# A change to a kernel

A Trainium2 kernel in raw Bass. Each change is traced through the code before it is run; then its result is given, and at the end why.

## The inputs

From the reference program:

~~~python
kernel_name = 'mk_sandwich_d1_jaxref_r4_8cb6d6'
_drawn_inputs = setup_inputs
def setup_inputs(seed: int=0):
    np.random.seed(seed)
    _w = jnp.asarray
    def _L0_attn_setup():
        import jax, jax.numpy as jnp
        import numpy as np
        B, S, H, NH, MRP = (4, 256, 256, 16, 64)
        DK = H // NH
        VOCAB = 2 * MRP + 1
        def _rel_idx(seq_len):
            r = jnp.arange(seq_len)
            dist = r[None, :] - r[:, None]
            return jnp.clip(dist, -MRP, MRP) + MRP
        key = jax.random.key(seed)
        ks = jax.random.split(key, 12)
        sc = 1.0 / np.sqrt(H)
        inp = {'x': jax.random.normal(ks[0], (B, S, H), jnp.float32), 'mask': jnp.ones((B, S), jnp.int32), 'Wq': jax.random.normal(ks[1], (H, H), jnp.float32) * sc, 'bq': jnp.zeros((H,), jnp.float32), 'Wk': jax.random.normal(ks[2], (H, H), jnp.float32) * sc, 'bk': jnp.zeros((H,), jnp.float32), 'Wv': jax.random.normal(ks[3], (H, H), jnp.float32) * sc, 'bv': jnp.zeros((H,), jnp.float32), 'Wo': jax.random.normal(ks[4], (H, H), jnp.float32) * sc, 'bo': jnp.zeros((H,), jnp.float32), 'embK': jax.random.normal(ks[5], (VOCAB, DK), jnp.float32), 'embV': jax.random.normal(ks[6], (VOCAB, DK), jnp.float32)}
        return inp
    _L0_attn_in = _L0_attn_setup()
    def _L0_ffn_setup():
        import jax, jax.numpy as jnp
        import numpy as np
        THRESH_FACTOR = 0.7
        def ternary_quantize(w):
            delta = THRESH_FACTOR * jnp.mean(jnp.abs(w))
            return jnp.where(w > delta, 1.0, jnp.where(w < -delta, -1.0, 0.0)).astype(w.dtype)
        key = jax.random.key(seed)
        k1, k2, k3 = jax.random.split(key, 3)
        B, S, D_IN, D_OUT = (8, 1024, 256, 256)
        inp = {'input': jax.random.normal(k1, (B, S, D_IN), dtype=jnp.float32), 'weight': jax.random.normal(k2, (D_OUT, D_IN), dtype=jnp.float32) * (1.0 / np.sqrt(D_IN)), 'alpha': jnp.ones((1,), dtype=jnp.float32), 'bias': jax.random.normal(k3, (D_OUT,), dtype=jnp.float32) * (1.0 / np.sqrt(D_IN))}
        return inp
    _L0_ffn_in = _L0_ffn_setup()
    _d = {'L0_attn_x': _L0_attn_in['x'], 'L0_attn_mask': _L0_attn_in['mask'], 'L0_attn_Wq': _L0_attn_in['Wq'], 'L0_attn_bq': _L0_attn_in['bq'], 'L0_attn_Wk': _L0_attn_in['Wk'], 'L0_attn_bk': _L0_attn_in['bk'], 'L0_attn_Wv': _L0_attn_in['Wv'], 'L0_attn_bv': _L0_attn_in['bv'], 'L0_attn_Wo': _L0_attn_in['Wo'], 'L0_attn_bo': _L0_attn_in['bo'], 'L0_attn_embK': _L0_attn_in['embK'], 'L0_attn_embV': _L0_attn_in['embV'], 'L0_ffn_weight': _L0_ffn_in['weight'], 'L0_ffn_alpha': _L0_ffn_in['alpha'], 'L0_ffn_bias': _L0_ffn_in['bias']}
    _x0 = _d['L0_attn_x']
    _d['L0_attn_x'] = jax.random.normal(jax.random.fold_in(jax.random.key(seed), 1), (8, 1024, 256), dtype=_x0.dtype)
    del _x0
    return _d
def setup_inputs(seed=0):
    import zlib
    import numpy as np
    out = dict(_drawn_inputs(seed))
    spreads = {'L0_attn_bq': (0.0, 0.1),
     'L0_attn_bk': (0.0, 0.8),
     'L0_attn_bv': (0.0, 0.1),
     'L0_attn_bo': (0.0, 0.1)}
    factors = {'L0_ffn_bias': 8.0}
    for name, (base, spread) in spreads.items():
        noise = np.random.default_rng([zlib.crc32(name.encode()), seed]).standard_normal(out[name].shape)
        drawn = base * np.exp(spread * noise) if base else spread * noise
        out[name] = jnp.asarray(drawn.astype(out[name].dtype))
    for name, factor in factors.items():
        out[name] = (out[name] * factor).astype(out[name].dtype)
    return out
~~~

## The kernel

This version passes the check below. Parts that the changes do not touch are left out, as marked.

~~~python
from contextlib import ExitStack
import numpy as np
import concourse.bass as bass
from concourse import mybir
F32 = mybir.dt.float32
BF16 = mybir.dt.bfloat16
I32 = mybir.dt.int32
ALU = mybir.AluOpType
ACT = mybir.ActivationFunctionType
AX = mybir.AxisListType
P = 128
B, S, H = 8, 1024, 256
NH, D, MRP = 16, 16, 64
VOCAB = 2 * MRP + 1
T = S // P
G = 2
HG = NH // G
STEPS = B * G * T
QPARTS = (0, 0, 0, 1, 1, 2)
KPARTS = (1, 0, 2, 0, 1, 0)
NB = len(QPARTS)
SPLIT = NB * D
FAR = SPLIT + 3
ROWS = FAR + 2
QDROWS = SPLIT + 6
CHUNK = 2
NCHUNK = T // CHUNK
CT = CHUNK * P
WIN = 2 * P
# ... lines 30 to 43 stand in the diff
    def up(self, n):
        self.value += n
        return (self, self.value)
class Queue:
    def __init__(self, done):
        self.items, self.done, self.seen = [], done, {}
    def wait(self, after):
        for sem, value in after:
            if self.seen.get(sem, 0) < value:
                self.seen[sem] = value
                self.items.append(lambda e, s=sem.handle, v=value: e.wait_ge(s, v))
    def do(self, f, after=(), signal=True):
        self.wait(after)
        if signal:
            tok = self.done.up(1)
            self.items.append(lambda e: f(e).then_inc(self.done.handle, 1))
            return tok
        self.items.append(f)
        return None
    def dma(self, out, in_, sem, after=()):
        self.wait(after)
        tok = sem.up(16)
        self.items.append(lambda e: e.dma_start(out, in_).then_inc(sem.handle, 16))
        return tok
    def run(self, engine):
# ... lines 69 to 78 stand in the diff
    for c in range(0, S, HALF):
        k = (c + first) % S
        side = "L" if k < P * t else "C" if k < P * t + P else "R"
        if runs and c % 512 and runs[-1][3] == side and runs[-1][1] + runs[-1][2] == k:
            runs[-1][2] += HALF
        else:
            runs.append([c, k, HALF, side])
# ... lines 86 to 92 stand in the diff
        def sb(name, shape, dt=F32):
            return ctx.enter_context(nc.sbuf_tensor(name, shape, dt))
        def ps(name, cols):
            return ctx.enter_context(nc.psum_tensor(name, [P, cols], F32))
        def sem(name):
            return Sem(ctx.enter_context(nc.semaphore(name)))
        scores = ps("scores", S)
        logitsT = [ps(f"logitsT{i}", 512) for i in range(3)]
# ... lines 101 to 107 stand in the diff
        bo, bf = sb("bo", [P, H]), sb("bf", [P, H])
        alpha = sb("alpha", [P, 1])
        relmask, relsum = sb("relmask", [P, QG]), sb("relsum", [P, D])
        headmask, kfar = sb("headmask", [P, HG]), sb("kfar", [P, 2])
        farw = sb("farw", [P, 2, HG])
        partmask = sb("partmask", [SPLIT, 3])
        embk6 = sb("embk6", [SPLIT, VOCAB])
        bandtab = [sb(f"bandtab{i}", [SPLIT, PW], BF16) for i in range(2)]
        reltab = sb("reltab", [P, WIN, D])
        relbase = sb("relbase", [P, 2, D])
        small = sb("small", [P, 8])
        ks = [sb(f"ks{i}", [ROWS, HG, S], BF16) for i in range(2)]
        qs = [sb(f"qs{i}", [ROWS, 2, HG, P], BF16) for i in range(QRING)]
# ... lines 121 to 136 stand in the diff
        xnT = sb("xnT", [P, 2, CT])
        qf = sb("qf", [P, G, CT])
# ... lines 139 to 150 stand in the diff
        rs = [sb(f"rs{i}", [P, 4, CHUNK]) for i in range(4)]
        qd = [nc.dram_tensor(f"qd{i}", [G, QDROWS, HG, S], BF16).ap() for i in range(2)]
        kd = [nc.dram_tensor(f"kd{i}", [G, SPLIT, HG, S], BF16).ap() for i in range(2)]
        BROW = HALF + PW + P
        bs = [nc.dram_tensor(f"bs{i}", [HG, P, BROW], F32) for i in range(2)]
        nmd = [nc.dram_tensor(f"nmd{i}", [HG, 2, P], BF16) for i in range(2)]
        PE = Queue(sem("pe_done"))
        DVE = Queue(sem("dve_done"))
        ACTQ = Queue(sem("act_done"))
        POOL = Queue(sem("pool_done"))
        SP = Queue(sem("sp_done"))
        s_const, s_zero, s_x = sem("s_const"), sem("s_zero"), sem("s_x")
        s_chunk = {w: [[sem(f"s_{w}{i}_{c}") for c in range(NCHUNK)] for i in range(2)] for w in ("qd", "far", "kd")}
        s_ks = [[sem(f"s_ks{i}_{c}") for c in range(NCHUNK)] for i in range(2)]
        s_q = [sem(f"s_q{i}") for i in range(QRING)]
        s_nmw, s_nm = [sem(f"s_nmw{i}") for i in range(2)], [sem(f"s_nm{i}") for i in range(2)]
        s_bw, s_br = [sem(f"s_bw{i}") for i in range(2)], [sem(f"s_br{i}") for i in range(BRING)]
        s_xt, s_out = [sem(f"s_xt{i}") for i in range(2)], [sem(f"s_out{i}") for i in range(2)]
        def load(dst, src):
            return SP.dma(dst, src, s_const)
        for t_, n in ((wq, "WqT"), (wk, "WkT"), (wv, "WvT"), (wo, "WoT"), (wf, "WfT")):
            load(t_[:], a[n].rearrange("(i p) o -> p i o", p=P))
        for t_, n in ((ident, "ident"), (bq, "bq"), (bk, "bk"), (relmask, "relmask"), (relsum, "relsum"),
                      (headmask, "headmask"), (kfar, "kfar"), (partmask, "partmask"), (embk6, "embk6")):
            load(t_[:], a[n])
        for t_, n in ((vb_raw, "bv"), (bo[:], "bo"), (bf[:], "bf"), (alpha[:], "alpha")):
            load(t_, a[n].partition_broadcast(P))
        load(vbase[:], a["efarV"].partition_broadcast(P))
# ... lines 179 to 192 stand in the diff
            DVE.do(lambda e, t_=t_: e.memset(t_[SPLIT:ROWS, :, :], 1.0))
        v_ones = DVE.do(lambda e: e.memset(oacc[:], 0.0))
        reltab_ready = None
        for i, (n0, n1) in enumerate(((0, HALF + P), (HALF + P, WIN))):
            reltab_ready = POOL.do(lambda e, i=i, n0=n0, n1=n1: e.tensor_tensor(
                reltab[:, n0:n1, :], reltab[:, n0:n1, :],
                relbase[:, i:i + 1, :].broadcast_to([P, n1 - n0, D]), ALU.subtract), [consts])
        vbase_ready = None
        for i in range(2):
            vbase_ready = POOL.do(lambda e, i=i: e.tensor_tensor(vbase[:, i, :], vbase[:, i, :], vb_raw, ALU.add),
                                  [consts])
# ... lines 204 to 210 stand in the diff
                bt_f[0:SPLIT, c:c + n], embk6[:, r:r + n], embk6[:, base:base + 1], None, ALU.subtract),
                [consts, (DVE.done, DVE.done.value)])
            if c == 0:
                continue
            for part in range(3):
                prev = DVE.do(lambda e, tab=tab: e.tensor_copy(qp[0][0:SPLIT, 0, 0:PW], bt_f[0:SPLIT, 0:PW]), [prev])
                keep = bandtab[tab]
                if part == 0:
                    prev = DVE.do(lambda e, k=keep: e.tensor_scalar(
                        bt_p[0:SPLIT, 0:PW], qp[0][0:SPLIT, 0, 0:PW], partmask[:, 0:1], None, ALU.mult), [prev])
                else:
                    prev = DVE.do(lambda e, i=part: e.scalar_tensor_tensor(
                        bt_p[0:SPLIT, 0:PW], qp[0][0:SPLIT, 0, 0:PW], partmask[:, i:i + 1],
                        bt_p[0:SPLIT, 0:PW], ALU.mult, ALU.add), [prev])
                prev = DVE.do(lambda e: e.tensor_tensor(bt_f[0:SPLIT, 0:PW], bt_f[0:SPLIT, 0:PW],
# ... lines 226 to 233 stand in the diff
        for i in range(2):
            DVE.do(lambda e, i=i: e.tensor_scalar(above[:], wf[:, i, :], small[:, 1:2], None, ALU.is_gt), [prev])
            prev = DVE.do(lambda e, i=i: e.tensor_scalar(below[:], wf[:, i, :], small[:, 2:3], None, ALU.is_lt), [prev])
            prev = DVE.do(lambda e, i=i: e.tensor_tensor(above[:], above[:], below[:], ALU.subtract), [prev])
            wf_ready = prev = DVE.do(lambda e, i=i: e.tensor_scalar(wf[:, i, :], above[:], alpha[:, 0:1], None, ALU.mult), [prev])
        bank = {"n": 0, "free": [wf_ready, v_ones]}
        def small_bank():
            i = bank["n"] % 2
            bank["n"] += 1
            return i, misc[i], bank["free"][i]
        def freed(i, tok):
            bank["free"][i] = tok
        ln_used = [[] for _ in range(4)]
        def inv_std(k, srcs, after):
            n = len(srcs)
            r = rs[k]
            for i, s_ in enumerate(srcs):
                prev = DVE.do(lambda e, s_=s_, i=i: e.bn_stats(stats[k][:, i, :], s_), after + ln_used[k])
            for i in range(n):
                prev = DVE.do(lambda e, i=i: e.bn_aggr(mv[k][:, i, :], stats[k][:, i, :]), [prev])
            prev = DVE.do(lambda e: e.tensor_scalar(r[:, 0, 0:n], mv[k][:, 0:n, 1], EPS, None, ALU.add), [prev])
            v, h_, y, w_ = (r[:, j, 0:n] for j in range(4))
            POOL.do(lambda e: e.tensor_scalar(h_, v, -0.5, None, ALU.mult), [prev])
            prev = POOL.do(lambda e: e.tensor_scalar(y.bitcast(I32), v.bitcast(I32), -0.5, float(0x5f3759df),
                                                     ALU.mult, ALU.add))
            for _ in range(3):
                prev = POOL.do(lambda e: e.tensor_tensor(w_, y, y, ALU.mult), [prev])
                prev = POOL.do(lambda e: e.tensor_tensor(w_, w_, h_, ALU.mult), [prev])
                prev = POOL.do(lambda e: e.tensor_scalar(w_, w_, 1.5, None, ALU.add), [prev])
                prev = POOL.do(lambda e: e.tensor_tensor(y, y, w_, ALU.mult), [prev])
            return prev
        def normed(q, k, i, dst, src, after):
            tok = q.do(lambda e: e.tensor_scalar(dst, src, mv[k][:, i, 0:1], rs[k][:, 2, i:i + 1],
                                                 ALU.subtract, ALU.mult), after)
            ln_used[k] = [tok]
            return tok
# ... lines 270 to 382 left out
        tok = {}
        def get(*key):
            return [tok[key]] if key in tok else []
        def load_k(n):
            b, g = divmod(n, G)
            for c in range(NCHUNK):
                k_loaded[n, c] = SP.dma(ks[n % 2][0:SPLIT, :, c * CT:(c + 1) * CT], kd[b % 2][g, :, :, c * CT:(c + 1) * CT],
                                        s_ks[n % 2][c], chunk_written[b, c] + [v_ones] + get("st_done", (n - 1) * T - 1))
        def load_q(s):
            n, t = divmod(s, T)
            b, g = divmod(n, G)
            i = s % QRING
            after = chunk_written[b, t // CHUNK] + get("st_done", s - QRING)
            src = qd[b % 2][g]
            for side in range(2):
                SP.dma(qs[i][0:SPLIT, side], src[0:SPLIT, :, t * P:(t + 1) * P], s_q[i], after)
                q_loaded[s] = SP.dma(qs[i][SPLIT:FAR, side],
                                     bass.AP(src.tensor, src.offset + (SPLIT + side) * HG * S + t * P,
                                             [[2 * HG * S, 3], [S, HG], [1, P]]), s_q[i], after)
        def band_raw(s, pair):
            i = s % QRING
            i_, m, free = small_bank()
            for j in range(2):
                h = 2 * pair + j
                for half in range(2):
                    mm = PE.do(lambda e, h=h, j=j, half=half, m=m: e.matmul(
                        m[HALF * half:HALF * (half + 1), j * PW:(j + 1) * PW],
                        ql[i][0:SPLIT, h, HALF * half:HALF * (half + 1)], bandtab[half][:], start=True, stop=True),
                        [q_loaded[s], tab_ready, free], signal=j == 1)
            ev = ACTQ.do(lambda e, m=m: e.activation(praw[:, 2 * pair:2 * pair + 2, :].rearrange("p h c -> p (h c)"),
                                                     m[:, 0:2 * PW], ACT.Copy), [mm] + get("bw", s - 1))
            freed(i_, ev)
            tok["praw", s] = ev
        def band_write(s):
            k = s % 2
            for half, c0 in ((0, HALF), (1, P)):
                rows = slice(HALF * half, HALF * (half + 1))
                tok["bw", s] = SP.dma(bs[k].ap()[:, rows, c0:c0 + PW].rearrange("h p c -> p h c"), praw[rows, :, :],
# ... lines 421 to 432 stand in the diff
            n, t = divmod(s, T)
            i, k, mx = s % QRING, ks[n % 2], maxes[s % 2]
            first = True
            kin = [k_loaded[n, c] for c in range(NCHUNK)] if t == 0 and h == 0 else []
            u = s * HG + h
            for c, key, length, side in score_pieces(t):
                after = [q_loaded[s]] + kin + get("max", u - 1, c // 512)
                last = c + length in (512, S)
                if side == "C":
                    for half, q_ in ((0, qr[i]), (1, ql[i])):
                        r = slice(HALF * half, HALF * (half + 1))
                        mm = PE.do(lambda e, r=r, q_=q_, c=c, key=key, length=length: e.matmul(
                            scores[r, c:c + length], q_[0:FAR, h, r], k[0:FAR, h, key:key + length],
                            start=True, stop=True), after, signal=last and half == 1)
                else:
                    q_ = ql[i] if side == "L" else qr[i]
                    mm = PE.do(lambda e, q_=q_, c=c, key=key, length=length: e.matmul(
                        scores[:, c:c + length], q_[0:FAR, h, :], k[0:FAR, h, key:key + length],
                        start=True, stop=True), after, signal=last)
# ... lines 452 to 461 stand in the diff
        def max_reduce(s):
            tok["negmax", s] = DVE.do(lambda e: e.tensor_reduce(negmax[s % 2][:], maxes[s % 2][:], AX.X, ALU.max, negate=True),
                                      [tok["max", s * HG + HG - 1, 1]] + get("nmT", s - 2))
        def max_rows(s):
            i_, m, free = small_bank()
            tr = PE.do(lambda e, m=m: e.matmul(m[0:HG, 0:P], negmax[s % 2][:], ident[:], start=True, stop=True,
                                               is_transpose=True), [tok["negmax", s], free])
            tok["nmT", s] = tr
            c1 = DVE.do(lambda e, m=m: e.tensor_copy(nm[:, 0], m[0:HG, 0:P]), [tr] + get("nmw", s - 1))
            tok["nm2", s] = DVE.do(lambda e, m=m: e.tensor_tensor(nm[:, 1], m[0:HG, 0:P], nm[:, 0], ALU.subtract), [c1])
            freed(i_, tok["nm2", s])
        def max_write(s):
            tok["nmw", s] = SP.dma(nmd[s % 2].ap(), nm[:], s_nmw[s % 2], [tok["nm2", s]] + get("nm", s - 2))
        def max_read(s):
            for side in range(2):
                tok["nm", s] = SP.dma(qs[s % QRING][FAR:ROWS, side],
                                      bass.AP(nmd[s % 2], 0, [[P, 2], [2 * P, HG], [1, P]]), s_nm[s % 2],
                                      [tok["nmw", s]] + get("st_done", s - QRING))
        bankT = {"n": 0}
        exp_tok = {}
        def weights(s, h, kind):
            n, t = divmod(s, T)
            i, k = s % QRING, ks[n % 2]
            tiles = tile_layout(t)[0 if kind == "X" else 1]
# ... lines 486 to 488 left out
            after = [tok["nm", s], q_loaded[s]] + get("exp", bankT["n"] - 4)
            for c, kt in enumerate(tiles):
                lhs = k[0:ROWS, h, kt * P:(kt + 1) * P]
                band_tile = kind == "X" and abs(kt - t) <= 1
                last = c == len(tiles) - 1
                if kt == t:
                    for half, q_ in ((0, qr[i]), (1, ql[i])):
                        mm = PE.do(lambda e, c=c, half=half, q_=q_, lhs=lhs: e.matmul(
                            m[:, c * P + HALF * half:c * P + HALF * (half + 1)], lhs,
                            q_[0:ROWS, h, HALF * half:HALF * (half + 1)], start=half == 0, stop=not band_tile,
                            skip_group_check=True), after, signal=False)
                else:
                    q_ = ql[i] if kt < t else qr[i]
                    mm = PE.do(lambda e, c=c, q_=q_, lhs=lhs: e.matmul(
# ... lines 503 to 515 stand in the diff
            e_ = ACTQ.do(lambda e: e.activation(dst, m[:], ACT.Exp), [mm] + free)
            tok["exp", bankT["n"] - 1] = e_
            exp_tok[s, h, kind] = e_
        def weighted(s, blk, kind):
            n, t = divmod(s, T)
# ... lines 521 to 584 stand in the diff
            ev = DVE.do(lambda e: e.tensor_tensor(
                attn[:, t, g * P:(g + 1) * P].rearrange("p (h d) -> p h d", d=D), view[:, :, 0:D],
                rsum[:].rearrange("p (h o) -> p h o", o=1).broadcast_to([P, HG, D]), ALU.mult),
                [rc] + get("att_read", b - 1, t))
            freed(i_, ev)
            tok["norm", s] = ev
# ... lines 591 to 645 stand in the diff
            z = zbuf[r % 2]
            zn = normed(DVE, 3, 0, z[:], z[:], [tok["iz", r]])
            tok["z", r] = POOL.do(lambda e: e.tensor_tensor(z[:], z[:], x1[r % 2][:], ALU.add), [zn])
        def tail_store(b, t):
            r = b * T + t
            last_tile[r % 2] = tok["stored", r] = SP.dma(otile[r], zbuf[r % 2][:], s_out[r % 2], [tok["z", r]])
        PE.wait([consts])
        ACTQ.wait([consts, vbase_ready])
        todo = {}
        def at(slot, f, *args):
            todo.setdefault(slot, []).append((f, args))
        for b in range(B):
            for c in range(NCHUNK):
                first = ((b - 1) * G * T + T + c) * HG + 12 if b else 8 * c - 60
                for x, stage in prep(b, c):
                    at(first + x, stage)
        for s in range(STEPS):
            n, t = divmod(s, T)
            b, g = divmod(n, G)
# ... lines 665 to 678 stand in the diff
            for blk in range(2):
                o = z + 4 * blk
                for j in range(4):
                    at(o + j // 2, weights, s, 4 * blk + j, "X")
                at(o + 2, weights, s, 4 * blk, "Y")
                at(o + 2, weights, s, 4 * blk + 1, "Y")
                at(o + 3, weighted, s, blk, "X")
# ... lines 686 to 698 stand in the diff
                        at(o - 3 + x, f, b, t)
        for slot in sorted(todo):
            for f, args in todo[slot]:
                f(*args)
        SP.wait([last_tile[0], last_tile[1]])
        with nc.Block() as block:
            @block.sync
            def _(e):
                SP.run(e)
            @block.gpsimd
            def _(e):
                POOL.run(e)
            @block.tensor
            def _(e):
                PE.run(e)
            @block.vector
            def _(e):
                DVE.run(e)
            @block.scalar
            def _(e):
                ACTQ.run(e)
def kernel(L0_attn_x, L0_attn_mask, L0_attn_Wq, L0_attn_bq, L0_attn_Wk, L0_attn_bk, L0_attn_Wv, L0_attn_bv, L0_attn_Wo,
# ... lines 721 to 725 left out
    order = np.arange(H).reshape(G, HG, D).transpose(0, 2, 1).reshape(-1)
    embK, embV = arr(L0_attn_embK), arr(L0_attn_embV)
    near = np.clip(np.arange(EXT) - EXT // 2, -MRP, MRP) + MRP
    p = np.arange(P)
    f32 = np.float32
    ins = {
        "x": arr(L0_attn_x).reshape(B * S, H),
        "WqT": arr(L0_attn_Wq).T[:, order], "WkT": arr(L0_attn_Wk).T[:, order],
# ... lines 734 to 756 left out
~~~

## The check

Each version is built for the chip and then run in the instruction-level simulator with its race detector on. The run must end, and the outputs must be finite and agree with the reference within bounds. A version can fail by a data race, a semaphore race, a deadlock, NaN or inf, wrong values, a read of memory that it has not written, or a refusal by the build. The simulator fills memory that was never written with NaN and refuses most reads of bytes that still belong to an earlier tile. The race detector takes semaphore waits and drains, with what follows from them, as order. Queue order serves between TensorE's matmuls and transposes, except in the row-tile case below; on another engine it does not order a compute instruction's write after an earlier compute instruction's read, whatever the distance. It also counts as data races, when nothing orders them, two engines on one PSUM bank and 32-partition quadrant, reads included; two matmuls from different row tiles of one tiling mode into one bank and quadrant; and two Pool instructions in which different Q7 cores both read or both write the same 16 partitions, the cores being counted from each operand's start partition. A wait on an engine's compute instruction covers its earlier compute instructions. Most reads of SBUF or PSUM bytes last written under another tensor's name are refused, padding included.

## Change 1, to the kernel above

~~~diff
--- before.py
+++ after.py
@@ -30,14 +30,13 @@
 HALF = P // 2
 FW, GW = P, HALF
 PW = FW + GW
-SLOT = WIN + HALF
 VW = D + 1
 QG = 8
 NQG = P // QG
 EXT = P + WIN - 1
 EPS = 1e-5
 LOWEST = -3.0e38
-QRING, BRING, VRING = 4, 3, 3
+QRING, BRING, VRING = 3, 3, 3
 class Sem:
     def __init__(self, handle):
         self.handle, self.value = handle, 0
@@ -69,10 +68,9 @@
         for f in self.items:
             f(engine)
 def tile_layout(t):
-    band = [k for k in (t - 1, t, t + 1) if 0 <= k < T]
-    rest = [k for k in range(T) if k not in band]
-    x = band + rest[:4 - len(band)]
-    return x, rest[4 - len(band):]
+    rest = [k for k in range(T) if abs(k - t) > 1]
+    x = [k if 0 <= k < T else rest.pop(0) for k in (t - 1, t, t + 1)] + [rest.pop(0)]
+    return x, rest
 def score_pieces(t):
     first = max(P * t - HALF, 0)
     runs = []
@@ -86,7 +84,7 @@
     return runs
 def window(t):
     width = WIN if 0 < t < T - 1 else WIN - HALF
-    return width, HALF + (HALF if t == 0 else 0)
+    return width, HALF if t == 0 else 0
 def build(nc, a, out):
     ctx = ExitStack()
     with ctx:
@@ -101,7 +99,6 @@
         oacc = ps("oacc", 512)
         misc = [ps(f"misc{i}", 512) for i in range(2)]
         ident = sb("ident", [P, P])
-        ones = sb("ones", [P, P])
         wq, wk, wv, wo, wf = (sb(n, [P, 2, H]) for n in ("wq", "wk", "wv", "wo", "wf"))
         bq, bk = sb("bq", [P, G]), sb("bk", [P, G])
         vbase = sb("vbase", [P, 2, H])
@@ -121,16 +118,16 @@
         ql, qr = ([q_[:, side] for q_ in qs] for side in range(2))
         vl = [sb(f"vl{i}", [P, T, HG, VW]) for i in range(VRING)]
         vr = [sb(f"vr{i}", [P, T, HG, VW]) for i in range(VRING)]
-        band = [sb(f"band{i}", [P, HG * SLOT + HALF]) for i in range(BRING)]
+        band = [sb(f"band{i}", [P, HG, WIN]) for i in range(BRING)]
         praw = sb("praw", [P, HG, PW])
-        wx = sb("wx", [P, HG, 512])
+        wx = sb("wx", [P, 2, HG, 512])
         wy = sb("wy", [P, 4, 512])
-        junk = [sb(f"junk{i}", [P, WIN], BF16) for i in range(2)]
+        junk = sb("junk", [P, WIN], BF16)
         maxes = [sb(f"maxes{i}", [P, HG, 3]) for i in range(2)]
         negmax = [sb(f"negmax{i}", [P, HG]) for i in range(2)]
         nm = sb("nm", [HG, 2, P], BF16)
         relout = sb("relout", [P, 2, 512])
-        oT = sb("oT", [P, 2, P])
+        oT = sb("oT", [P, 2, 2, P])
         rsum = sb("rsum", [P, HG])
         attn = sb("attn", [P, T, H])
         xc = sb("xc", [P, CHUNK, H])
@@ -139,12 +136,10 @@
         qres = sb("qres", [P, G, CT])
         qp = [sb(f"qp{i}", [P, G, CT], BF16) for i in range(3)]
         fp = sb("fp", [2 * HG, 3, G, CT], BF16)
-        attT, x1T = sb("attT", [P, 2, P]), sb("x1T", [P, 2, P])
-        vb_raw = attT[:].rearrange("p i t -> p (i t)")
-        xt = [sb(f"xt{i}", [P, H]) for i in range(2)]
-        ybuf = [sb(f"ybuf{i}", [P, H]) for i in range(2)]
+        rowsT = sb("rowsT", [P, 2, P])
+        vb_raw = rowsT[:].rearrange("p i t -> p (i t)")
+        ybuf = sb("ybuf", [P, H])
         x1 = [sb(f"x1_{i}", [P, H]) for i in range(2)]
-        xn1 = sb("xn1", [P, H])
         zbuf = [sb(f"zbuf{i}", [P, H]) for i in range(2)]
         stats = [sb(f"stats{i}", [P, CHUNK, 6]) for i in range(4)]
         mv = [sb(f"mv{i}", [P, CHUNK, 2]) for i in range(4)]
@@ -179,14 +174,14 @@
         load(relbase[:], a["relbase"].partition_broadcast(P))
         ext = a["extV"]
         consts = load(reltab[:].rearrange("p n d -> p (n d)"), bass.AP(ext.tensor, 0, [[D, P], [1, WIN * D]]))
-        ones_set = POOL.do(lambda e: e.memset(ones[:], 1.0))
+        ones = ybuf[:, 0:P]
+        ones_set = POOL.do(lambda e: e.memset(ones, 1.0))
         cleared = []
-        for t_ in band:
-            cleared.append(POOL.do(lambda e, t_=t_: e.memset(t_[:], 0.0)))
+        cleared = POOL.do(lambda e: e.memset(band[0][:, 0:2, :], 0.0))
         for i in range(2):
             zeroed = [SP.dma(bs[i].ap().rearrange("h p c -> p h c"),
-                             band[0][:, 0:BROW].rearrange("p (h c) -> p h c", h=1).broadcast_to([P, HG, BROW]),
-                             s_zero, [cleared[0]])]
+                             band[0][:].rearrange("p h c -> p (h c)")[:, 0:BROW].rearrange("p (h c) -> p h c", h=1)
+                             .broadcast_to([P, HG, BROW]), s_zero, [cleared])]
         for t_ in vl + vr:
             DVE.do(lambda e, t_=t_: e.memset(t_[:, :, :, D:VW], 1.0))
         for t_ in ks:
@@ -204,7 +199,7 @@
         for i in range(2):
             farw_ready = DVE.do(lambda e, i=i: e.tensor_scalar(farw[:, i, :], headmask[:], kfar[:, i:i + 1], None,
                                                                ALU.mult), [consts])
-        bt_f, bt_p = ybuf[1], ybuf[0]
+        bt_f, bt_p = x1[1], x1[0]
         jobs = [(0, 0, GW, 0, 0), (0, GW, FW, 0, VOCAB - 1), (1, 0, FW, 0, 0), (1, FW, GW, HALF, VOCAB - 1)]
         for tab, c, n, r, base in jobs:
             prev = DVE.do(lambda e, c=c, n=n, r=r, base=base: e.tensor_scalar(
@@ -226,8 +221,9 @@
                                                         qp[0][0:SPLIT, 0, 0:PW], ALU.subtract), [prev])
             tab_ready = DVE.do(lambda e, k=keep: e.tensor_copy(k[:, :], bt_p[0:SPLIT, 0:PW]), [prev])
         prev = DVE.do(lambda e: e.tensor_reduce(small[:, 0:1], wf[:], AX.XY, ALU.add, apply_absolute_value=True), [consts])
-        prev = PE.do(lambda e: e.matmul(misc[0][:, 0:1], ones[:], small[:, 0:1], start=True, stop=True),
+        prev = PE.do(lambda e: e.matmul(misc[0][:, 0:1], ones, small[:, 0:1], start=True, stop=True),
                      [prev, ones_set])
+        ones_used = prev
         prev = DVE.do(lambda e: e.tensor_scalar(small[:, 1:2], misc[0][:, 0:1], 1.0 / (H * H), 0.7, ALU.mult, ALU.mult), [prev])
         prev = DVE.do(lambda e: e.tensor_scalar(small[:, 2:3], small[:, 1:2], -1.0, None, ALU.mult), [prev])
         above, below = zbuf[0], zbuf[1]
@@ -421,12 +417,11 @@
                                       s_bw[k], [tok["praw", s]] + zeroed + get("br", s - 2))
         def band_read(s):
             k, i = s % 2, s % BRING
-            slots = band[i][:, 0:HG * SLOT].rearrange("p (h c) -> p h c", h=HG)
-            after = [tok["bw", s], cleared[-1]] + get("st_done", s - BRING)
-            for half, c0, o, w in ((0, HALF, HALF, HALF), (0, HALF + P, P, WIN - HALF),
-                                   (1, HALF, HALF, WIN - HALF), (1, HALF + WIN, WIN, HALF)):
+            after = [tok["bw", s]] + get("st_done", s - BRING)
+            for half, c0, o, w in ((0, HALF, 0, HALF), (0, HALF + P, HALF, WIN - HALF),
+                                   (1, HALF, 0, WIN - HALF), (1, HALF + WIN, WIN - HALF, HALF)):
                 rows = slice(HALF * half, HALF * (half + 1))
-                tok["br", s] = SP.dma(slots[rows, :, o:o + w],
+                tok["br", s] = SP.dma(band[i][rows, :, o:o + w],
                                       bass.AP(bs[k], HALF * half * BROW + c0, [[BROW - 1, HALF], [P * BROW, HG], [1, w]]),
                                       s_br[i], after)
         def row_max(s, h):
@@ -452,10 +447,9 @@
                 if c + length == 512:
                     full0 = mm
             width, off = window(t)
-            bcol = h * SLOT + off
             mxfree = get("negmax", s - 2)
             DVE.do(lambda e: e.tensor_tensor_reduce(
-                junk[u % 2][:, 0:width], scores[:, 0:width], band[s % BRING][:, bcol:bcol + width], 1.0, LOWEST,
+                junk[:, 0:width], scores[:, 0:width], band[s % BRING][:, h, off:off + width], 1.0, LOWEST,
                 ALU.add, ALU.max, mx[:, h, 0:1]), [full0, tok["br", s]] + mxfree + get("max", u - 1, 1) + [tab_ready])
             tok["max", u, 0] = DVE.do(lambda e: e.tensor_reduce(mx[:, h, 1:2], scores[:, width:512], AX.X, ALU.max))
             tok["max", u, 1] = DVE.do(lambda e: e.tensor_reduce(mx[:, h, 2:3], scores[:, 512:S], AX.X, ALU.max), [mm])
@@ -503,13 +497,19 @@
                         m[:, c * P:(c + 1) * P], lhs, q_[0:ROWS, h, :], start=True, stop=not band_tile,
                         skip_group_check=True), after, signal=last and not band_tile)
                 if band_tile:
-                    bc = h * SLOT + (kt - t + 1) * P
-                    mm = PE.do(lambda e, c=c, bc=bc: e.matmul(
-                        m[:, c * P:(c + 1) * P], band[s % BRING][:, bc:bc + P], ident[:], start=False, stop=True,
-                        is_transpose=True, skip_group_check=True), [tok["br", s]], signal=last)
+                    if kt < t:
+                        src, idn = band[s % BRING][0:HALF, h, 0:HALF], ident[0:HALF, 0:HALF]
+                        dst = m[HALF:P, c * P:c * P + HALF]
+                    elif kt == t:
+                        src, idn, dst = band[s % BRING][:, h, HALF:HALF + P], ident[:], m[:, c * P:(c + 1) * P]
+                    else:
+                        src, idn, dst = band[s % BRING][:, h, HALF + P:WIN], ident[:], m[0:HALF, c * P:(c + 1) * P]
+                    mm = PE.do(lambda e, src=src, idn=idn, dst=dst, kt=kt: e.matmul(
+                        dst, src, idn, start=False, stop=True, is_transpose=kt >= t, skip_group_check=True),
+                        [tok["br", s]], signal=last)
             tok["st_done", s] = mm
             if kind == "X":
-                dst, free = wx[:, h, :], get("rel", s - 1) + get("pvX", s - 1, h // 4)
+                dst, free = wx[:, s % 2, h, :], get("rel", s // 2 - 1) + get("pvX", s - 2, h // 4)
             else:
                 dst = wy[:, h % 4, :]
                 free = get("pvY", s - 1, 1) if h < 4 else get("pvY", s, 0)
@@ -521,64 +521,72 @@
             tiles = tile_layout(t)[0 if kind == "X" else 1]
             VL, VR = vl[n % VRING], vr[n % VRING]
             after = [exp_tok[s, 4 * blk + j, kind] for j in range(4)] + v_written[n]
-            if blk == 0 and kind == "X":
-                after = after + get("o_out", s - 1)
+            first = s % 2 == 0 and blk == 0 and kind == "X"
+            if first:
+                after = after + get("o_out", s // 2 - 1)
+            o0 = (s % 2 * 2 + blk) * P
             for c, kt in enumerate(tiles):
                 for j in range(4):
                     h = 4 * blk + j
                     V = VL if kt <= t else VR
-                    src = wx[:, h, :] if kind == "X" else wy[:, j, :]
+                    src = wx[:, s % 2, h, :] if kind == "X" else wy[:, j, :]
                     mm = PE.do(lambda e, V=V, h=h, j=j, c=c, kt=kt, src=src: e.matmul(
-                        oacc[32 * j:32 * j + VW, blk * P:(blk + 1) * P], V[:, kt, h, :], src[:, c * P:(c + 1) * P],
-                        start=blk == 0 and kind == "X" and c == 0, stop=True, skip_group_check=True),
+                        oacc[32 * j:32 * j + VW, o0:o0 + P], V[:, kt, h, :], src[:, c * P:(c + 1) * P],
+                        start=first and c == 0, stop=True, skip_group_check=True),
                         after, signal=c == len(tiles) - 1 and j == 3)
             tok["pv" + kind, s, blk] = mm
             if kind == "Y" and blk == 1:
                 v_read[n] = [mm]
                 tok["pv_all", s] = mm
-        def relative(s, part):
-            t = s % T
-            tiles = tile_layout(t)[0]
+        RG = 512 // (2 * HG * QG)
+        def relative(pair, part):
+            t = 2 * pair % T
             i_, m, free = small_bank()
-            after = [exp_tok[s, h, "X"] for h in range(HG)] + [free, reltab_ready]
-            for gq in range(NQG // 2):
-                q0 = (part * NQG // 2 + gq) * QG
-                near = [kt for kt in ((t - 1, t) if q0 < HALF else (t, t + 1)) if 0 <= kt < T]
-                for x, kt in enumerate(near):
-                    n0 = P * (kt - t) - (q0 + QG - 1) + (EXT // 2)
-                    c = tiles.index(kt) * P + q0
-                    mm = PE.do(lambda e, n0=n0, c=c, gq=gq, x=x, m=m, near=near: e.matmul(
-                        m[:, gq * HG * QG:(gq + 1) * HG * QG], reltab[:, n0:n0 + QG, :].rearrange("p n d -> p (n d)"),
-                        wx[:, :, c:c + QG], start=x == 0, stop=x == len(near) - 1),
-                        after, signal=gq == NQG // 2 - 1 and x == len(near) - 1)
-            if part == 1:
-                tok["rel", s] = mm
+            after = [exp_tok[2 * pair + j, h, "X"] for j in range(2) for h in range(HG)] + [free, reltab_ready]
+            for gq in range(RG):
+                q0 = (part * RG + gq) * QG
+                side = -1 if q0 < HALF else 1
+                has = [j for j in range(2) if 0 <= t + j + side < T]
+                for off, js in ((0, [0, 1]), (side, has)):
+                    n0 = P * off - (q0 + QG - 1) + (EXT // 2)
+                    c = (1 + off) * P + q0
+                    j0, j1 = js[0], js[-1] + 1
+                    o0 = (gq * 2 + j0) * HG * QG
+                    mm = PE.do(lambda e, n0=n0, c=c, j0=j0, j1=j1, o0=o0, m=m, off=off: e.matmul(
+                        m[:, o0:o0 + (j1 - j0) * HG * QG], reltab[:, n0:n0 + QG, :].rearrange("p n d -> p (n d)"),
+                        wx[:, j0:j1, :, c:c + QG], start=off == 0 , stop=off != 0, skip_group_check=True),
+                        after, signal=gq == RG - 1 and off != 0)
+            tok["rel", pair] = mm
+            if part == 2:
+                relative_sum(pair, 0)
             ev = DVE.do(lambda e, m=m: e.tensor_tensor(
-                relout[:, part, :].rearrange("p (a c) -> p a c", c=QG), m[:].rearrange("p (a c) -> p a c", c=QG),
+                relout[:, part % 2, :].rearrange("p (a c) -> p a c", c=QG), m[:].rearrange("p (a c) -> p a c", c=QG),
                 relmask[:].rearrange("p (a c) -> p a c", a=1).broadcast_to([P, 512 // QG, QG]), ALU.mult),
-                [mm] + get("relsum", s - 1))
+                [mm] + get("relsum_last"))
             freed(i_, ev)
-            tok["relout", s] = ev
-        def relative_sum(s):
-            src = relout[:].rearrange("p a (g h c) -> p (a g) h c", h=HG, c=QG)
-            for blk in range(2):
-                for j in range(4):
-                    h = 4 * blk + j
-                    mm = PE.do(lambda e, h=h, j=j, blk=blk: e.matmul(
-                        oacc[32 * j:32 * j + D, blk * P:(blk + 1) * P], relsum[:], src[:, :, h, :],
-                        start=False, stop=True, skip_group_check=True), [tok["relout", s]], signal=blk == 1 and j == 3)
-            tok["relsum", s] = mm
-        def out_copy(s):
-            tok["o_out", s] = ACTQ.do(lambda e: e.activation(oT[:].rearrange("p a q -> p (a q)"), oacc[:, 0:2 * P], ACT.Copy),
-                                      [tok["pv_all", s], tok["relsum", s]] + get("o_tr", s - 1))
+            tok["relout", pair, part] = ev
+        def relative_sum(pair, half):
+            src = relout[:].rearrange("p a (g j h c) -> p (a g) j h c", j=2, h=HG, c=QG)
+            for st_ in range(2):
+                for blk in range(2):
+                    o0 = (st_ * 2 + blk) * P + half * HALF
+                    for j in range(4):
+                        mm = PE.do(lambda e, st_=st_, h=4 * blk + j, j=j, o0=o0: e.matmul(
+                            oacc[32 * j:32 * j + D, o0:o0 + HALF], relsum[:], src[:, :, st_, h, :],
+                            start=False, stop=True, skip_group_check=True),
+                            [tok["relout", pair, 2 * half + 1]], signal=st_ == 1 and blk == 1 and j == 3)
+            tok["relsum_last",] = mm
+        def out_copy(pair):
+            tok["o_out", pair] = ACTQ.do(lambda e: e.activation(oT[:].rearrange("p j a q -> p (j a q)"), oacc[:], ACT.Copy),
+                                         [tok["pv_all", 2 * pair + 1], tok["relsum_last",]] + get("o_tr", 2 * pair - 1))
         def out_norm(s):
             n, t = divmod(s, T)
             b, g = divmod(n, G)
             i_, m, free = small_bank()
             for blk in range(2):
-                tr = PE.do(lambda e, blk=blk, m=m: e.matmul(m[:, blk * P:(blk + 1) * P], oT[:, blk, :], ident[:],
+                tr = PE.do(lambda e, blk=blk, m=m: e.matmul(m[:, blk * P:(blk + 1) * P], oT[:, s % 2, blk, :], ident[:],
                                                             start=True, stop=True, is_transpose=True),
-                           [tok["o_out", s], free])
+                           [tok["o_out", s // 2], free])
             tok["o_tr", s] = tr
             view = m[:, 0:2 * P].rearrange("p (h c) -> p h c", c=32)
             rc = DVE.do(lambda e: e.reciprocal(rsum[:], view[:, :, D]), [tr] + get("norm", s - 1))
@@ -591,55 +599,55 @@
         xtile = a["x"].rearrange("(n p) h -> n p h", p=P)
         otile = out.rearrange("(n p) h -> n p h", p=P)
         last_tile = {}
+        used = {"rowsT": [vbase_ready], "y": [ones_used]}
         def tail_load(b, t):
             r = b * T + t
-            tok["xt", r] = SP.dma(xt[r % 2][:], xtile[r], s_xt[r % 2], get("x1", r - 2))
-        def transposed(src, dst, after, dst_free):
+            tok["xt", r] = SP.dma(x1[r % 2][:], xtile[r], s_xt[r % 2], [tab_ready] + get("z", r - 2))
+        def transposed(src, after):
             i_, m, free = small_bank()
             for ih in range(2):
                 tr = PE.do(lambda e, ih=ih, m=m: e.matmul(m[:, ih * P:(ih + 1) * P], src[:, ih * P:(ih + 1) * P], ident[:],
                                                           start=True, stop=True, is_transpose=True), after + [free])
-            ev = ACTQ.do(lambda e, m=m: e.activation(dst[:].rearrange("p i t -> p (i t)"), m[:, 0:H], ACT.Copy),
-                         [tr] + dst_free)
+            ev = ACTQ.do(lambda e, m=m: e.activation(rowsT[:].rearrange("p i t -> p (i t)"), m[:, 0:H], ACT.Copy),
+                         [tr] + used["rowsT"])
             freed(i_, ev)
             return tr, ev
-        def linear(srcT, w, bias, dst, after, dst_free):
+        def linear(w, bias, dst, after, dst_free):
             i_, m, free = small_bank()
             for ih in range(2):
-                mm = PE.do(lambda e, ih=ih, m=m: e.matmul(m[:, 0:H], srcT[:, ih, :], w[:, ih, :], start=ih == 0, stop=ih == 1),
+                mm = PE.do(lambda e, ih=ih, m=m: e.matmul(m[:, 0:H], rowsT[:, ih, :], w[:, ih, :], start=ih == 0, stop=ih == 1),
                            after + [free], signal=ih == 1)
             ev = DVE.do(lambda e, m=m: e.tensor_tensor(dst[:], m[:, 0:H], bias[:], ALU.add), [mm] + dst_free)
             freed(i_, ev)
-            return mm, ev
+            used["rowsT"] = [mm]
+            return ev
         def tail_attT(b, t):
             r = b * T + t
-            tok["att_read", b, t], tok["attT", r] = transposed(attn[:, t, :], attT, [tok["norm", (b * G + 1) * T + t]],
-                                                               get("wo", r - 1))
+            tok["att_read", b, t], tok["attT", r] = transposed(attn[:, t, :], [tok["norm", (b * G + 1) * T + t]])
         def tail_wo(b, t):
             r = b * T + t
-            y = ybuf[r % 2]
-            tok["wo", r], ev = linear(attT, wo, bo, y, [tok["attT", r]], get("x1", r - 2))
-            tok["iy", r] = inv_std(1, [y[:]], [ev])
+            ev = linear(wo, bo, ybuf, [tok["attT", r]], used["y"])
+            tok["iy", r] = inv_std(1, [ybuf[:]], [ev])
         def tail_x1(b, t):
             r = b * T + t
-            y = ybuf[r % 2]
-            yn = normed(DVE, 1, 0, y[:], y[:], [tok["iy", r]])
-            tok["x1", r] = POOL.do(lambda e: e.tensor_tensor(x1[r % 2][:], y[:], xt[r % 2][:], ALU.add),
-                                   [yn, tok["xt", r]] + get("z", r - 2))
+            yn = normed(DVE, 1, 0, ybuf[:], ybuf[:], [tok["iy", r]])
+            tok["x1", r] = POOL.do(lambda e: e.tensor_tensor(x1[r % 2][:], ybuf[:], x1[r % 2][:], ALU.add),
+                                   [yn, tok["xt", r]])
+            used["y"] = [tok["x1", r]]
         def tail_norm(b, t):
             r = b * T + t
             tok["ix", r] = inv_std(2, [x1[r % 2][:]], [tok["x1", r]])
         def tail_normed(b, t):
             r = b * T + t
-            iv = tok["ix", r]
-            tok["xn1", r] = normed(DVE, 2, 0, xn1[:], x1[r % 2][:], [iv] + get("x1tr", r - 1))
+            tok["xn1", r] = normed(DVE, 2, 0, ybuf[:], x1[r % 2][:], [tok["ix", r]] + used["y"])
         def tail_x1T(b, t):
             r = b * T + t
-            tok["x1tr", r], tok["x1T", r] = transposed(xn1, x1T, [tok["xn1", r]], get("ff", r - 1))
+            tr, tok["x1T", r] = transposed(ybuf, [tok["xn1", r]])
+            used["y"] = [tr]
         def tail_ff(b, t):
             r = b * T + t
             z = zbuf[r % 2]
-            tok["ff", r], ev = linear(x1T, wf, bf, z, [tok["x1T", r], wf_ready], get("stored", r - 2))
+            ev = linear(wf, bf, z, [tok["x1T", r], wf_ready], get("stored", r - 2))
             tok["iz", r] = inv_std(3, [z[:]], [ev])
         def tail_out(b, t):
             r = b * T + t
@@ -665,14 +673,14 @@
             z = s * HG
             if t == 0:
                 at(z - 18, load_k, n)
-            at(z - 24, load_q, s)
+            at(z - 17, load_q, s)
             for pair in range(HG // 2):
-                at(z - 20 + pair, band_raw, s, pair)
-            at(z - 16, band_write, s)
-            at(z - 15, band_read, s)
+                at(z - 15 + pair // 2, band_raw, s, pair)
+            at(z - 13, band_write, s)
+            at(z - 12, band_read, s)
             for h in range(HG):
-                at(z - 12 + h, row_max, s, h)
-            at(z - 5, max_reduce, s)
+                at(z - 11 + h, row_max, s, h)
+            at(z - 4, max_reduce, s)
             at(z - 4, max_rows, s)
             at(z - 3, max_write, s)
             at(z - 2, max_read, s)
@@ -686,13 +694,16 @@
                 at(o + 3, weights, s, 4 * blk + 2, "Y")
                 at(o + 3, weights, s, 4 * blk + 3, "Y")
                 at(o + 5, weighted, s, blk, "Y")
-            at(z + 6, relative, s, 0)
-            at(z + 7, relative, s, 1)
-            at(z + 8, relative_sum, s)
-            at(z + 9, out_copy, s)
-            at(z + 10, out_norm, s)
+            if s % 2:
+                pair = s // 2
+                for part in range(4):
+                    at(z + 6 + part // 2, relative, pair, part)
+                at(z + 8, relative_sum, pair, 1)
+                at(z + 9, out_copy, pair)
+                at(z + 10, out_norm, s - 1)
+                at(z + 11, out_norm, s)
             if g == 1:
-                o = z + 11 if b == B - 1 else z + 11 + T * HG - HG
+                o = z + 11 + T * HG - HG if b < B - 1 else z + 14 if s % 2 else z + 20
                 for x, f in enumerate((tail_load, None, None, tail_attT, tail_wo, None, tail_x1, tail_norm, None, tail_normed,
                                        tail_x1T, tail_ff, None, tail_out, tail_store)):
                     if f:
~~~

### Trace

1. The diff, hunk by hunk.
 - Constants: `SLOT` removed, `QRING` 4 to 3.
 - `tile_layout`: X order becomes t-1, t, t+1, other. `window`: offsets 64 lower.
 - Tensors: `ones`, `xt`, `xn1`, `attT`, `x1T` go; `band` is [P,8,256], `wx` has two slots, `oT` four blocks, `ybuf` and `junk` one buffer, `rowsT` new.
 - Setup: `ones` lives in `ybuf`, only part of `band[0]` is cleared, `bt_f`/`bt_p` sit in `x1`.
 - `band_read`, `row_max`, `weights`: new band columns and smaller band matmuls.
 - `weighted`, `relative`, `relative_sum`, `out_copy`, `out_norm`: work on pairs of steps, all 512 columns of `oacc`.
 - Tail: shared `ybuf`, `rowsT`, with `used`; x loads into `x1`. Schedule slots move.

2. Space. Bytes per partition: weights and small tables up to `bandtab` 16364; `reltab`, `relbase`, `small` 16544 (32908); `ks` 32768 (65676); `qs` 3 x 4096 (77964); V rings 26112 (104076); `band` 24576 (128652); `praw` 6144 (134796); `wx` 32768 (167564); `wy` 8192 (175756); `junk`, `maxes`, `negmax`, `nm` 1280 (177036); `relout` 4096, `oT` 2048, `rsum` 32, `attn` 8192 (191404); `xc`, `xnT`, `qf`, `qres` 8192 (199596); `qp`, `fp` 6144 (205740); `rowsT`, `ybuf`, `x1`, `zbuf` 6144 (211884); `stats`, `mv`, `rs` 384, total 212268. The Trainium skill's SBUF page leaves about 208 KiB, 212992 bytes. It fits by 724; rounding each tensor to 32 bytes adds 276 and still fits. Growth is only 256 bytes.

3. Tile order. t=0: rest [2..7], X = [2,0,1,3], Y = [4..7]. t=3: X = [2,3,4,0], Y = [1,5,6,7]. t=7: X = [6,7,0,1], Y = [2..5]. Always four and four. X position 3 is never a band tile, so its matmul has `signal=last and not band_tile` true and `st_done` is a real token.

4. Band contents. The four reads fill rows 0-63 at 0:64 and 64:256, rows 64-127 at 0:192 and 192:256, so no byte stays unwritten. Each column is the old one minus 64, matching `window` (t=0: 64, width 192; t=7: 0, width 192). Does dropping part of the band lose values? For kt<t, keys -64..-1 against queries 64..127 give distances of at most -65, clipped and hence zero after the base is subtracted; only queries 0..63 count, which is `band[0:64, h, 0:64]` into `m[64:128, c*P:c*P+64]`. For kt>t only keys 128..191 lie in range, giving a [64,128] output in `m[0:64]`. The middle uses columns 64:192. Right on all three.

5. PSUM legality of those matmuls. Each accumulates straight after the K=101 matmuls that set the bits of its columns in all quadrants. The next tile's `start` clears bits, not data. The kt<t matmul has K=64 at row 0 and output partition 64; no matmul uses a row tile at 64 into this bank, so two row tiles of one mode never meet. Elements not covered by a final `stop` are unharmed: the skill's PSUM page gives that flag no hardware effect, and the group check is skipped.

6. Clearing. `band[0][:, 0:2, :]` is 512 columns, and `BROW` is 384. The zero DMAs wait for the memset; `band_write` waits `zeroed` (value 32, both DMAs), and `band_read` waits `bw`. The first overwrite of `band[0]` is ordered.

7. Does the ring of 3 miss a wait? `load_q(s)` runs in slot z-17. The last `weights(s-3, .., "Y")` is in slot (z-24)+7 = z-17 and was appended by an earlier `s`, hence emitted first. `get("st_done", s - QRING)` finds the final token. `max_read` at z-2 and `band_read` at z-12 come later. DVE's band reads precede `nm` of that step, on which its `weights` waited.

8. Row maximum. `row_max(s,7)` and `max_reduce`, `max_rows` share z-4, appended in that order. `row_max(s,0)` at z-11 follows `row_max(s-1,7)` at z-12. The single `junk` is rewritten after `get("max", u - 1, 1)`, a later DVE instruction than its previous writer.

9. `wx` slots. Writing slot s%2 waits `pvX` of s-2 and `rel` of pair s//2-1. For s=2 the pair 0 has its part 3 in slot 8+7=15, before slot 16. For s=3 the same token serves.

10. `relative`. RG=4; part 0 covers q0 0..24, part 3 96..120. n0: off 0 gives 184-q0, from 184 down to 64; off -1 gives 56-q0, down to 0; off 1 gives 312-q0, from 248, ending at 256. All inside `reltab`. Columns are gq*128+j*64. Pair 0, side -1: `has` = [1], o0 gains 64; pair 3, side 1: `has` = [0]. Bits of the group were set by the off-0 matmul, so the side adds. Position 0 holding tile 2 at t=0 is not read.

11. `relout` reuse. Part 2 emits `relative_sum(pair, 0)` before its own DVE write, which then waits `relsum_last`. Part 3 waits the same. Half 1 is summed in slot z+8, and the next pair's part 0 waits that. The view (a g) merges 512 = 4 x 128; h and st_ select 64 queries, landing at half*64. Correct.

12. `oacc`. Only even s, blk 0, X, c=0 uses `start`, once per quadrant; the other three column blocks find clear bits and overwrite, then add. `relative_sum` half 0 in z+7 follows `weighted(s,1,"X")` in z+7. `out_copy` in z+9 follows the last Y there. The next `start` is at z+11 and waits `o_out`. Unwritten partitions were zeroed by the memset over all 512 columns. `oT` reuse waits `o_tr` of 2*pair-1.

13. Tail at spacing 8: A's `tail_ff` and B's `tail_attT` share a slot, A first, so `used["rowsT"]` is A's matmul. Last batch: even tiles start at z+20, odd at z+14, so B trails A by 2. Slot 6: A x1, then B wo. Slot 8: B x1. Slot 9: A normed waits B's x1, then B norm reuses stats 2 after `ln_used`. Slot 10 A x1T, 11 A ff then B normed, 12 B x1T, 13 A out then B ff. No live `ybuf` or `rowsT` value is overwritten, nor the `mv`/`rs` sets.

14. `x1`: the load waits `z` of r-2, emitted 3 slots earlier or more at either spacing, and `tab_ready` for the table scratch. `ybuf` first waits `ones_used`, `rowsT` waits `vbase_ready`. `norm` tokens exist: even at z+18 against attT z+20, odd z+11 against z+14. Attention reuse in the next batch, 75 or 82 slots later, follows attT at 67.

15. Forecast. Every wait names a token emitted earlier, so no cycle forms. The riskiest new access is the shared `ybuf` in the last batch, closed by `[tok["ix", r]] + used["y"]`; next are the tight SBUF total and the K=64 band matmul. A pass is expected.

Verdict before the run: it passes the check (chance of passing: 84 in 100).

### Result

The version passed the check.

## Why change 1 passed

A near version was refused by the build:

~~~text
AssertionError: ran out of SBUF while allocating tensor ybuf (dt.float32[128, 256]); need 1024B, have 800B (base=228544, top=229344)
  line 763, in kernel: build(nc, aps, out)
  line 142, in build: ybuf = sb("ybuf", [P, H])
  line 92, in sb: return ctx.enter_context(nc.sbuf_tensor(name, shape, dt))
~~~

From that version to this one (the hunks that bear on the fault; 3 others are left out):

~~~diff
--- before.py
+++ after.py
@@ -37,5 +37,5 @@
 EPS = 1e-5
 LOWEST = -3.0e38
-QRING, BRING, VRING = 4, 3, 3
+QRING, BRING, VRING = 3, 3, 3
 class Sem:
     def __init__(self, handle):
@@ -100,5 +100,4 @@
         misc = [ps(f"misc{i}", 512) for i in range(2)]
         ident = sb("ident", [P, P])
-        ones = sb("ones", [P, P])
         wq, wk, wv, wo, wf = (sb(n, [P, 2, H]) for n in ("wq", "wk", "wv", "wo", "wf"))
         bq, bk = sb("bq", [P, G]), sb("bk", [P, G])
@@ -124,5 +123,5 @@
         wx = sb("wx", [P, 2, HG, 512])
         wy = sb("wy", [P, 4, 512])
-        junk = [sb(f"junk{i}", [P, WIN], BF16) for i in range(2)]
+        junk = sb("junk", [P, WIN], BF16)
         maxes = [sb(f"maxes{i}", [P, HG, 3]) for i in range(2)]
         negmax = [sb(f"negmax{i}", [P, HG]) for i in range(2)]
@@ -176,5 +175,6 @@
         ext = a["extV"]
         consts = load(reltab[:].rearrange("p n d -> p (n d)"), bass.AP(ext.tensor, 0, [[D, P], [1, WIN * D]]))
-        ones_set = POOL.do(lambda e: e.memset(ones[:], 1.0))
+        ones = ybuf[:, 0:P]
+        ones_set = POOL.do(lambda e: e.memset(ones, 1.0))
         cleared = []
         cleared = POOL.do(lambda e: e.memset(band[0][:, 0:2, :], 0.0))
@@ -222,6 +222,7 @@
             tab_ready = DVE.do(lambda e, k=keep: e.tensor_copy(k[:, :], bt_p[0:SPLIT, 0:PW]), [prev])
         prev = DVE.do(lambda e: e.tensor_reduce(small[:, 0:1], wf[:], AX.XY, ALU.add, apply_absolute_value=True), [consts])
-        prev = PE.do(lambda e: e.matmul(misc[0][:, 0:1], ones[:], small[:, 0:1], start=True, stop=True),
+        prev = PE.do(lambda e: e.matmul(misc[0][:, 0:1], ones, small[:, 0:1], start=True, stop=True),
                      [prev, ones_set])
+        ones_used = prev
         prev = DVE.do(lambda e: e.tensor_scalar(small[:, 1:2], misc[0][:, 0:1], 1.0 / (H * H), 0.7, ALU.mult, ALU.mult), [prev])
         prev = DVE.do(lambda e: e.tensor_scalar(small[:, 2:3], small[:, 1:2], -1.0, None, ALU.mult), [prev])
@@ -449,5 +450,5 @@
             mxfree = get("negmax", s - 2)
             DVE.do(lambda e: e.tensor_tensor_reduce(
-                junk[u % 2][:, 0:width], scores[:, 0:width], band[s % BRING][:, h, off:off + width], 1.0, LOWEST,
+                junk[:, 0:width], scores[:, 0:width], band[s % BRING][:, h, off:off + width], 1.0, LOWEST,
                 ALU.add, ALU.max, mx[:, h, 0:1]), [full0, tok["br", s]] + mxfree + get("max", u - 1, 1) + [tab_ready])
             tok["max", u, 0] = DVE.do(lambda e: e.tensor_reduce(mx[:, h, 1:2], scores[:, width:512], AX.X, ALU.max))
@@ -597,5 +600,5 @@
         otile = out.rearrange("(n p) h -> n p h", p=P)
         last_tile = {}
-        used = {"rowsT": [vbase_ready], "y": []}
+        used = {"rowsT": [vbase_ready], "y": [ones_used]}
         def tail_load(b, t):
             r = b * T + t
@@ -671,12 +674,12 @@
             if t == 0:
                 at(z - 18, load_k, n)
-            at(z - 24, load_q, s)
+            at(z - 17, load_q, s)
             for pair in range(HG // 2):
-                at(z - 20 + pair, band_raw, s, pair)
-            at(z - 16, band_write, s)
-            at(z - 15, band_read, s)
+                at(z - 15 + pair // 2, band_raw, s, pair)
+            at(z - 13, band_write, s)
+            at(z - 12, band_read, s)
             for h in range(HG):
-                at(z - 12 + h, row_max, s, h)
-            at(z - 5, max_reduce, s)
+                at(z - 11 + h, row_max, s, h)
+            at(z - 4, max_reduce, s)
             at(z - 4, max_rows, s)
             at(z - 3, max_write, s)
~~~

The tightest place is SBUF space. The doubled `wx` adds 16384 bytes per partition, and the whole change still grows by 256. The near version stopped at `ybuf = sb("ybuf", [P, H])`: "need 1024B, have 800B", with base 228544 and top 229344. The deciding limit is that message's top. The skill page gives only about 208 KiB usable.

Three edits free 5120 bytes: `QRING` 3 saves 4096, dropping the `ones` tensor 512, the single `junk` 512. The base before `ybuf` becomes 223424. `ybuf`, `x1` and `zbuf` take 5120 and the LayerNorm buffers 384, or 512 if each is padded to 32 bytes, which leaves 288 free (416 unpadded). Undoing any one edit would overflow again (not run).

The savings need order. `ones` now lies in `ybuf`, and `used = {"rowsT": [vbase_ready], "y": [ones_used]}` holds back the first tail write. The single `junk` is rewritten only after `get("max", u - 1, 1)`. With three query slots, `load_q` must see the final `st_done` of s-3. Its last `weights` is emitted in slot z-17, which is why `at(z - 17, load_q, s)` replaces z-24; at z-24 no final token would exist (not run).

On a chip. No chip run of this version is shown, and a pass in the simulator leaves that open.

The trace in hindsight. The forecast was right. Step 2 decided it by adding the buffers up, and steps 7, 8 and 14 close what the savings share. Its tensor sum of 212268 and growth of 256 recount exactly, but "It fits by 724" is false: the message's base and top leave 416 bytes, or 288 after padding (its own padded figure would be 448). The pass settles, for the simulator, the K=64 band matmul of step 5 and the shared `ybuf` of step 13.

To carry over. When a change doubles one buffer and pays by shrinking rings and aliasing scratch, sum SBUF to the byte against the allocator's own top, then check that each reused slot waits for the last reader's token and that this token is already emitted.
